# A change to a kernel

A Trainium2 kernel in raw Bass for eight cores. Each change is traced through the code before it is run; then its result is given, and at the end why.

## The inputs

From the reference program:

~~~python
kernel_name = 'mk_dlrm_tower_d1_rec_r8_55c258'
~~~

The reference program's inputs, by name, type and shape, before any split over the cores:

~~~text
r_dense_features: float32 [2048, 128]
ids: int32 [2048, 26]
tbl_0: float32 [12500, 128]
tbl_1: float32 [1250, 128]
tbl_2: float32 [1000, 128]
tbl_3: float32 [12500, 128]
tbl_4: float32 [1250, 128]
tbl_5: float32 [1250, 128]
tbl_6: float32 [1000, 128]
tbl_7: float32 [125000, 128]
tbl_8: float32 [1000, 128]
tbl_9: float32 [1000, 128]
tbl_10: float32 [12500, 128]
tbl_11: float32 [1000, 128]
tbl_12: float32 [1250, 128]
tbl_13: float32 [1000, 128]
tbl_14: float32 [12500, 128]
tbl_15: float32 [1000, 128]
tbl_16: float32 [1250, 128]
tbl_17: float32 [1000, 128]
tbl_18: float32 [12500, 128]
tbl_19: float32 [1000, 128]
tbl_20: float32 [1000, 128]
tbl_21: float32 [12500, 128]
tbl_22: float32 [12500, 128]
tbl_23: float32 [12500, 128]
tbl_24: float32 [1250, 128]
tbl_25: float32 [1250, 128]
W_top1: float32 [607, 512]
b_top1: float32 [512]
W_top2: float32 [512, 256]
b_top2: float32 [256]
W_top3: float32 [256, 1]
~~~

## The kernel

This version passes the check below. Lines that stand in the diff are not repeated here, as marked.

~~~python
import concourse.bass as bass
from concourse import mybir
from contextlib import ExitStack
F32 = mybir.dt.float32
F32R = mybir.dt.float32r
I32 = mybir.dt.int32
ALU = mybir.AluOpType
ACT = mybir.ActivationFunctionType
CORES = 8
BATCH = 2048
P = 128
ROWS = BATCH // CORES
TILES = ROWS // P
TABLES = 26
# ... lines 15 to 31 stand in the diff
COLS = 7
BLOCK = 64
BLOCKS = ROWS // BLOCK
BLOCKS_OF_TILE = P // BLOCK
PER_BLOCK = len(GATHERED) * BLOCK // P
QUAD = 4
QUADS = -(-PER_BLOCK // QUAD)
GATHER_FEATURES = P // BLOCK
GROUP = P // STRIP
SEQ = BLOCK // GROUP
# ... lines 42 to 50 stand in the diff
            return ctx.enter_context(nc.sbuf_tensor(name, shape, dt))
        def pb(name, shape):
# ... lines 53 to 61 stand in the diff
        raw = sb("raw", [P, RAW, SEL, P])
        table_lo = sb("table_lo", [P, HELD, PARTED, P], F32R)
        table_hi = sb("table_hi", [P, HELD, PARTED, P], F32R)
        sel_rows = sb("sel_rows", [SEL, ROWS + SEL], I32)
# ... lines 66 to 80 stand in the diff
        h2 = sb("h2", [P, K2, ROWS])
        y_sb = sb("y_sb", [1, ROWS])
        blank = sb("blank", [P, P], F32R)
        blank_out = sb("blank_out", [P, 1])
        ps = [pb(f"ps{i}", [P, 2, 4 * P]) for i in range(3)]
        ps_t = [pb(f"ps_t{i}", [P, QUAD, P]) for i in range(QUADS)]
        def pair_bank(k):
# ... lines 88 to 95 stand in the diff
            return slice(P * u, P * (u + 1))
# ... lines 97 to 104 stand in the diff
        padded = sem("padded")
        row_idx_ready = sem("row_idx_ready")
        first_row_ready = sem("first_row_ready")
        sel_rows_ready = sem("sel_rows_ready")
        ids_spread = sem("ids_spread")
        act_idx_ready = sem("act_idx_ready")
        dve_idx_ready = sem("dve_idx_ready")
        act_one_hot_ready = sem("act_one_hot_ready")
        dve_one_hot_ready = sem("dve_one_hot_ready")
# ... lines 114 to 119 stand in the diff
        dve_sel_out = sem("dve_sel_out")
        transposed = sem("transposed")
        act_quads_out = sem("act_quads_out")
        dve_quads_out = sem("dve_quads_out")
        dense_out = sem("dense_out")
        w1_ready = sem("w1_ready")
        gram_ready = sem("gram_ready")
# ... lines 127 to 133 stand in the diff
        layer3 = sem("layer3")
        y_ready = sem("y_ready")
        y_out = sem("y_out")
        def act_quads(k, q):
            return QUADS * k + q + 1 if k < BLOCKS_OF_TILE else QUADS * BLOCKS_OF_TILE + k - BLOCKS_OF_TILE + q
        def dve_quads(k):
            return k - BLOCKS_OF_TILE + 1
        def gathers_of(q):
            return range(QUAD * q, min(QUAD * (q + 1), PER_BLOCK))
        def quad_slots(k, q):
            first = 1 + SEL + GATHER_FEATURES * QUAD * q
            last = first + GATHER_FEATURES * len(gathers_of(q))
# ... lines 146 to 153 stand in the diff
            return pair_bank(k).rearrange("p (f n) -> p f n", n=ROWS)[:, :, samples.start:samples.stop]
        def strip(i):
            return slice(STRIP * i, STRIP * (i + 1))
        def own_products(k, i, j):
            first = SLOTS * (i % 2) + COLS * j
            places = ps[k % 2][strip(i), :, 0:SEQ // 2 * PAIR_COLS].rearrange("a b (q m) -> a b q m", m=PAIR_COLS)
            return places[:, :, :, first:first + COLS].rearrange("a b q c -> a c b q")
        def product_strip(k, i, j):
            first = BLOCK * k + SEQ * i
            return products[strip(j), :, first:first + SEQ].rearrange("a c (b q) -> a c b q", b=2)
        ACT_STRIPS, DVE_STRIPS = range(0, GROUP // 2), range(GROUP // 2, GROUP)
        block = ctx.enter_context(nc.Block())
# ... lines 166 to 183 stand in the diff
        @block.gpsimd
        def _(pool):
            def gather(k, g):
                at = PER_BLOCK * k + g
                pool.indirect_dma_start(
                    rows[:, k, g, :], None, joined_table,
                    bass.IndirectOffsetOnAxis(row_idx[:, at:at + 1], 0)).then_inc(gathered[k][g // QUAD], 16)
            def pad_et(k, g):
                samples = slice(BLOCK * k + BLOCK * g // PER_BLOCK, BLOCK * k + BLOCK * (g + 1) // PER_BLOCK)
                pool.memset(et[:, samples, FEATS:STRIP], 0.0).then_inc(padded, 1)
# ... lines 194 to 201 stand in the diff
        def _(pe):
            def spread_ids(k):
                for i in range(2):
# ... lines 205 to 214 stand in the diff
                        pe.wait_ge(act_one_hot_ready, s + 1)
                    if 2 * k >= PARTED:
                        pe.wait_ge(chunks_in[s], 16)
                        for f in (2 * k, 2 * k + 1):
# ... lines 219 to 233 stand in the diff
                    pe.wait_ge(act_quads_out, act_quads(k - 1, q))
                elif k > BLOCKS_OF_TILE and q == 0:
                    pe.wait_ge(dve_quads_out, dve_quads(k - 1))
                elif k > BLOCKS_OF_TILE:
                    pe.wait_ge(act_quads_out, act_quads(k - 1, q))
                for g in gathers_of(q):
                    last = nc.tensor.transpose(ps_t[q][:, g - QUAD * q, :], rows[:, k, g, :], ident)
                last.then_inc(transposed, 1)
            def gram(k):
                if k == 0:
                    pe.wait_ge(dense_out, 1)
# ... lines 245 to 251 stand in the diff
                if k >= BLOCKS_OF_TILE:
                    pe.wait_ge(dve_quads_out, dve_quads(k))
                if k >= 2:
                    pe.wait_ge(act_products, k - 1)
                    pe.wait_ge(dve_products, k - 1)
                for q in range(SEQ):
                    for p in range(2):
                        first = BLOCK * k + 2 * SEQ * p + 2 * q
                        both = et[:, first:first + 2, :]
                        place = slice(q % (SEQ // 2) * PAIR_COLS, (q % (SEQ // 2) + 1) * PAIR_COLS)
# ... lines 262 to 292 stand in the diff
                if u == 0:
                    pe.wait_ge(dve_quads_out, dve_quads(BLOCKS - 1))
                else:
                    pe.wait_ge(y_ready, u)
                for k, h2_ready in enumerate((act_h2_ready, dve_h2_ready)):
                    pe.wait_ge(h2_ready, u + 1)
                    last = nc.tensor.matmul(y_bank(u), w3_sb[:, k:k + 1], h2[:, k, tile(u)], start=(k == 0), stop=(k == K2 - 1))
                last.then_inc(layer3, 1)
            def keep_warm(count):
                zeros_moving = blank.rearrange("p (o b) -> p o b", o=1).broadcast_to([P, 4, P])
                for _ in range(count):
                    nc.tensor.matmul(ps_t[0][:, :, :], blank[:, :], zeros_moving, start=True, stop=True)
            pe.wait_ge(zeros, 1)
            keep_warm(5)
# ... lines 307 to 339 stand in the diff
        def _(act):
# ... lines 341 to 353 stand in the diff
                    act.wait_ge(consts_in, 16)
                    act.wait_ge(act_idx_ready, len(ACT_SHIFTS))
                else:
                    act.wait_ge(act_one_hot_ready, s)
                if s >= HOTS:
                    act.wait_ge(stepped, s - HOTS + 1)
                nc.scalar.activation(squares[:, :], pair_idx(k), ACT.Square, bias=minus_chunk[:, s:s + 1]).then_inc(squares_ready, 1)
                act.wait_ge(squares_ready, s + 1)
                nc.scalar.activation(one_hot[:, s % HOTS, 2 * k:2 * k + 2, :].rearrange("p f n -> p (f n)"), squares[:, :],
                                     ACT.Relu, bias=1.0, scale=-1.0).then_inc(act_one_hot_ready, 1)
            def keep_selected(k, samples):
                act.wait_ge(selected[k], 1)
                nc.scalar.copy(sel_slots(k, samples), sel_sums(k, samples)).then_inc(act_sel_out, 1)
            def keep_dense():
                act.wait_ge(dense_in, 16)
                nc.scalar.copy(et[:, :, 0].rearrange("a (m q i) -> a m i q", q=SEQ, i=2),
                               dense[:, :].rearrange("a (m i q) -> a m i q", i=2, q=SEQ)).then_inc(dense_out, 1)
            def keep_quad(k, q):
                act.wait_ge(transposed, QUADS * k + q + 1)
                nc.scalar.copy(quad_slots(k, q), quad_features(q)).then_inc(act_quads_out, 1)
            def keep_products(k):
                act.wait_ge(gram_ready, k + 1)
                for i in ACT_STRIPS:
                    for j in range(GROUP):
# ... lines 378 to 424 stand in the diff
                elif s == 0:
# ... lines 426 to 440 stand in the diff
            def keep_quad(k, q):
                dve.wait_ge(transposed, QUADS * k + q + 1)
                nc.vector.tensor_copy(quad_slots(k, q), quad_features(q)).then_inc(dve_quads_out, 1)
            def keep_products(k):
                dve.wait_ge(gram_ready, k + 1)
                for i in DVE_STRIPS:
# ... lines 447 to 484 stand in the diff
    import concourse.bacc as bacc
    from concourse.bass_utils import run_bass_kernel_spmd
    nc = bacc.Bacc("TRN2", target_bir_lowering=False, num_devices=1)
    w_top1 = np.asarray(inputs["W_top1"])
    a, b = np.triu_indices(FEATS, k=1)
    slot = np.argsort(SLOT_FEATURES)
    low, high = np.minimum(slot[a], slot[b]), np.maximum(slot[a], slot[b])
    w_pairs = np.zeros((P, COLS, H1), w_top1.dtype)
# ... lines 493 to 532 stand in the diff
~~~

## The check

Each version is built for the chip and then run in the instruction-level simulator with its race detector on. The run must end, and the outputs must be finite and agree with the reference within bounds. A version can fail by a data race, a semaphore race, a deadlock, NaN or inf, wrong values, a read of memory that it has not written, or a refusal by the build. The simulator fills memory that was never written with NaN and refuses most reads of bytes that still belong to an earlier tile.

## Change 1, to the kernel above

~~~diff
--- before.py
+++ after.py
@@ -15,17 +15,22 @@
 FEATS = TABLES + 1
 SIZES = [12500, 1250, 1000, 12500, 1250, 1250, 1000, 125000, 1000, 1000, 12500, 1000, 1250,
          1000, 12500, 1000, 1250, 1000, 12500, 1000, 1000, 12500, 12500, 12500, 1250, 1250]
-SELECTED = [t for t in range(TABLES) if SIZES[t] <= 8 * P]
+EIGHTS = [t for t in range(TABLES) if SIZES[t] <= 8 * P]
+TENS = [t for t in range(TABLES) if 8 * P < SIZES[t] <= 10 * P][:2]
+SELECTED = TENS + EIGHTS
 GATHERED = [t for t in range(TABLES) if t not in SELECTED]
 SEL = len(SELECTED)
 PAIRS = SEL // 2
 CHUNKS = [-(-SIZES[t] // P) for t in SELECTED]
-STEPS = [(c, sum(c < n for n in CHUNKS)) for c in list(range(min(CHUNKS), max(CHUNKS))) + list(range(min(CHUNKS)))]
+STEPS = min(CHUNKS)
+EXTRA = max(CHUNKS) - STEPS
+LARGE = len(TENS)
 WHOLE = 2
 PARTED = SEL - WHOLE
-RAW, HELD, HOTS = 4, 3, 3
-PIECE = 640
+RAW, HELD, HOTS = 4, 2, 3
 DVE_PAIRS = PAIRS - 1
+SECOND_LOT = 2
+LOTS = 2
 SLOT_FEATURES = [0] + [1 + t for t in SELECTED + GATHERED]
 SLOTS = 28
 STRIP = 32
@@ -42,9 +47,8 @@
 PAIR_COLS = 2 * SLOTS
 H1, H2 = 512, 256
 K1, K2 = H1 // P, H2 // P
-W1_STEPS = COLS + 2
-W_PIECE = 512
-def dlrm(nc, x, ids, sel_ids, joined_table, chunks, consts, weights, y):
+W_PIECE = 1536
+def dlrm(nc, x, ids, sel_ids, joined_table, chunks, extra, consts, dense_weights, weights, y):
     ctx = ExitStack()
     with ctx:
         def sb(name, shape, dt=F32):
@@ -53,9 +57,9 @@
             return ctx.enter_context(nc.psum_tensor(name, shape, F32))
         def sem(name):
             return ctx.enter_context(nc.semaphore(name))
-        idx = sb("idx", [P, 1 + 2 * BLOCKS * PER_BLOCK], I32)
-        base_idx = idx[:, 1:].rearrange("p (i g) -> p i g", i=2)
-        first_row = sb("first_row", [P, 1])
+        idx = sb("idx", [P, 2 + 2 * BLOCKS * PER_BLOCK], I32)
+        base_idx = idx[:, 2:].rearrange("p (i g) -> p i g", i=2)
+        first_rows = sb("first_rows", [P, 2])
         row_idx = sb("row_idx", [P, BLOCKS * PER_BLOCK], I32)
         rows = sb("rows", [P, BLOCKS, PER_BLOCK, P])
         et = sb("et", [P, ROWS, STRIP])
@@ -66,15 +70,20 @@
         sel_rows_r = sb("sel_rows_r", [SEL, ROWS + SEL], F32R)
         sel_idx = sb("sel_idx", [P, SEL, ROWS])
         one_hot = sb("one_hot", [P, HOTS, SEL, ROWS], F32R)
+        raw_extra = sb("raw_extra", [P, EXTRA, LARGE, P])
+        extra_lo = sb("extra_lo", [P, EXTRA, LARGE, P], F32R)
+        extra_hi = sb("extra_hi", [P, EXTRA, LARGE, P], F32R)
+        extra_hot = sb("extra_hot", [P, EXTRA, LARGE, ROWS], F32R)
         squares = sb("squares", [P, 2 * ROWS])
-        consts_sb = sb("consts_sb", [P, P + CHUNKS[0] + K1 + 2 * K2])
+        consts_sb = sb("consts_sb", [P, P + STEPS + K1 + 2 * K2])
         ident = consts_sb[:, 0:P]
-        minus_chunk = consts_sb[:, P:P + CHUNKS[0]]
-        b1_sb, b2_sb, w3_sb = (consts_sb[:, P + CHUNKS[0] + first:P + CHUNKS[0] + last]
+        minus_chunk = consts_sb[:, P:P + STEPS]
+        b1_sb, b2_sb, w3_sb = (consts_sb[:, P + STEPS + first:P + STEPS + last]
                                for first, last in ((0, K1), (K1, K1 + K2), (K1 + K2, K1 + 2 * K2)))
-        w_sb = sb("w_sb", [P, W1_STEPS * H1 + K1 * H2])
-        w1 = w_sb[:, 0:W1_STEPS * H1].rearrange("p (c n) -> p c n", n=H1)
-        w2_sb = w_sb[:, W1_STEPS * H1:W1_STEPS * H1 + K1 * H2].rearrange("p (k n) -> p k n", n=H2)
+        w_dense = sb("w_dense", [P, 2, H1])
+        w_rest = sb("w_rest", [P, COLS * H1 + K1 * H2])
+        w1 = w_rest[:, 0:COLS * H1].rearrange("p (c n) -> p c n", n=H1)
+        w2_sb = w_rest[:, COLS * H1:COLS * H1 + K1 * H2].rearrange("p (k n) -> p k n", n=H2)
         dense = sb("dense", [P, ROWS])
         products = sb("products", [P, COLS, ROWS])
         h1 = sb("h1", [P, K1, ROWS])
@@ -88,8 +97,15 @@
             return ps[k // 2][:, k % 2, :]
         def table_sums(f):
             return pair_bank(f // 2)[:, ROWS * (f % 2):ROWS * (f % 2 + 1)]
-        def layer_bank(h):
-            return ps[2][:, h % 2, 0:P]
+        def first_layer(u, h):
+            return ps[2][:, u, P * h:P * h + P]
+        def second_layer(u, h):
+            return ps[u][:, h, 0:P]
+        def first_row(k):
+            kind = int(2 * k < LARGE)
+            return first_rows[:, kind:kind + 1]
+        def lots_done(s):
+            return LOTS + s
         def y_bank(u):
             return ps_t[0][0:1, u, :]
         def tile(u):
@@ -97,8 +113,10 @@
         idx_in = sem("idx_in")
         sel_rows_in = sem("sel_rows_in")
         consts_in = sem("consts_in")
-        chunks_in = [sem(f"chunks_in{s}") for s in range(len(STEPS))]
+        chunks_in = [sem(f"chunks_in{s}") for s in range(STEPS)]
+        extra_in = sem("extra_in")
         dense_in = sem("dense_in")
+        dense_weights_in = sem("dense_weights_in")
         weights_in = sem("weights_in")
         gathered = [[sem(f"gathered{k}_{q}") for q in range(QUADS)] for k in range(BLOCKS)]
         zeros = sem("zeros")
@@ -114,6 +132,9 @@
         squares_ready = sem("squares_ready")
         hi_ready = sem("hi_ready")
         lo_ready = sem("lo_ready")
+        extra_hi_ready = sem("extra_hi_ready")
+        extra_lo_ready = sem("extra_lo_ready")
+        extra_hot_ready = sem("extra_hot_ready")
         stepped = sem("stepped")
         selected = [sem(f"selected{k}") for k in range(PAIRS)]
         act_sel_out = sem("act_sel_out")
@@ -127,7 +148,8 @@
         act_products = sem("act_products")
         dve_products = sem("dve_products")
         layer1 = sem("layer1")
-        h1_ready = sem("h1_ready")
+        act_h1_ready = sem("act_h1_ready")
+        dve_h1_ready = sem("dve_h1_ready")
         layer2 = sem("layer2")
         act_h2_ready = sem("act_h2_ready")
         dve_h2_ready = sem("dve_h2_ready")
@@ -146,8 +168,10 @@
             return et[:, BLOCK * k:BLOCK * (k + 1), first:last].rearrange("p n f -> p f n")
         def quad_features(q):
             return ps_t[q][:, 0:len(gathers_of(q)), :].rearrange("p g (i n) -> p (g i) n", n=BLOCK)
-        ACT_PARTS = [(k, range(0, ROWS)) for k in (PAIRS - 1, 0, 1)]
-        DVE_PARTS = [(k, range(P * u, P * (u + 1))) for u in range(TILES) for k in range(2, PAIRS - 1)]
+        FIRST_TILE, SECOND_TILE, BOTH = range(0, P), range(P, ROWS), range(0, ROWS)
+        ACT_PARTS = [(5, BOTH), (2, BOTH), (1, BOTH)]
+        DVE_PARTS = [(4, BOTH), (3, FIRST_TILE), (0, FIRST_TILE), (0, SECOND_TILE), (3, SECOND_TILE)]
+        LAST_ORDER = (5, 4, 2, 3, 1, 0)
         def sel_slots(k, samples):
             return et[:, samples.start:samples.stop, 1 + 2 * k:3 + 2 * k].rearrange("p n f -> p f n")
         def sel_sums(k, samples):
@@ -166,18 +190,16 @@
         @block.sync
         def _(sp):
             sp.dma_start(idx[:, :], ids).then_inc(idx_in, 16)
-            sp.dma_start(sel_rows[:, :], sel_ids).then_inc(sel_rows_in, 16)
-            for s, (c, count) in enumerate(STEPS):
+            for s in range(STEPS):
                 if s >= RAW:
                     sp.wait_ge(stepped, s - RAW + 1)
-                pieces = raw[:, s % RAW, 0:count, :].rearrange("p f d -> p (f d)")
-                sp.dma_start(pieces.rearrange("p (i e) -> p i e", i=chunks[s].shape[0]),
-                             chunks[s].rearrange("i p e -> p i e")).then_inc(chunks_in[s], 16)
-                if s == 0:
-                    sp.dma_start(consts_sb[:, :], consts).then_inc(consts_in, 16)
-                elif s == RAW - 1:
+                sp.dma_start(raw[:, s % RAW, :, :].rearrange("p f d -> p (f d)"), chunks[s]).then_inc(chunks_in[s], 16)
+                if s == RAW - 1:
                     sp.dma_start(dense[:, :], x).then_inc(dense_in, 16)
-            sp.dma_start(w_sb.rearrange("p (i e) -> p i e", e=W_PIECE), weights.rearrange("i p e -> p i e")).then_inc(weights_in, 16)
+                    sp.dma_start(raw_extra.rearrange("p c f d -> p (c f d)"), extra).then_inc(extra_in, 16)
+                elif s == RAW:
+                    sp.dma_start(w_dense.rearrange("p c n -> p (c n)"), dense_weights).then_inc(dense_weights_in, 16)
+            sp.dma_start(w_rest.rearrange("p (i e) -> p i e", e=W_PIECE), weights.rearrange("i p e -> p i e")).then_inc(weights_in, 16)
             sp.wait_ge(y_ready, TILES)
             sp.dma_start(y.rearrange("b o -> o b"), y_sb[:, :]).then_inc(y_out, 16)
             sp.wait_ge(y_out, 16)
@@ -194,8 +216,9 @@
             pool.wait_ge(row_idx_ready, 1)
             for k in range(BLOCKS):
                 for g in range(PER_BLOCK):
-                    if PER_BLOCK * k + g > 0:
-                        pool.wait_ge(padded, PER_BLOCK * k + g)
+                    n = PER_BLOCK * k + g
+                    if n > 0:
+                        pool.wait_ge(padded, n)
                     gather(k, g)
                     pad_et(k, g)
         @block.tensor
@@ -205,10 +228,12 @@
                     last = nc.tensor.matmul(table_sums(2 * k + i), sel_rows_r[:, ROWS + 2 * k + i:ROWS + 2 * k + i + 1].broadcast_to([SEL, P]),
                                             sel_rows_r[:, 0:ROWS], start=True, stop=True)
                 last.then_inc(ids_spread, 1)
+            def split_products(f, hi, lo, hots, opens, ends):
+                nc.tensor.matmul(table_sums(f), hi, hots, start=(opens and f % 2 == 0), stop=False)
+                return nc.tensor.matmul(table_sums(f), lo, hots, start=False, stop=(ends and f % 2 == 1))
             def select(s):
-                ends = s == len(STEPS) - 1
-                pe.wait_ge(lo_ready, s + 1)
-                for k in [PAIRS - 1] + list(range(PAIRS - 1)) if ends else range(PAIRS):
+                ends = s == STEPS - 1
+                for k in LAST_ORDER if ends else [PAIRS - 1] + list(range(PAIRS - 1)):
                     if k < DVE_PAIRS:
                         pe.wait_ge(dve_one_hot_ready, DVE_PAIRS * s + k + 1)
                     else:
@@ -219,15 +244,21 @@
                             last = nc.tensor.matmul(table_sums(f), raw[:, s % RAW, f, :], one_hot[:, s % HOTS, f, :].bitcast(F32),
                                                     start=(s == 0 and f % 2 == 0), stop=(ends and f % 2 == 1))
                     else:
+                        pe.wait_ge(lo_ready, 1 if s == 0 and k < SECOND_LOT else lots_done(s))
                         for f in (2 * k, 2 * k + 1):
-                            nc.tensor.matmul(table_sums(f), table_hi[:, s % HELD, f, :], one_hot[:, s % HOTS, f, :],
-                                             start=(s == 0 and f % 2 == 0), stop=False)
-                            last = nc.tensor.matmul(table_sums(f), table_lo[:, s % HELD, f, :], one_hot[:, s % HOTS, f, :],
-                                                    start=False, stop=(ends and f % 2 == 1))
-                    if ends:
+                            last = split_products(f, table_hi[:, s % HELD, f, :], table_lo[:, s % HELD, f, :],
+                                                  one_hot[:, s % HOTS, f, :], s == 0, ends and f >= LARGE)
+                    if ends and 2 * k >= LARGE:
                         last.then_inc(selected[k], 1)
                 if not ends:
                     last.then_inc(stepped, 1)
+            def select_extra():
+                pe.wait_ge(extra_lo_ready, 1)
+                for c in range(EXTRA):
+                    pe.wait_ge(extra_hot_ready, c + 1)
+                    for f in range(LARGE):
+                        last = split_products(f, extra_hi[:, c, f, :], extra_lo[:, c, f, :], extra_hot[:, c, f, :], False, c == EXTRA - 1)
+                last.then_inc(selected[0], 1)
             def transpose_quad(k, q):
                 pe.wait_ge(gathered[k][q], 16 * len(gathers_of(q)))
                 if 1 <= k <= BLOCKS_OF_TILE:
@@ -245,7 +276,7 @@
                 pe.wait_ge(padded, PER_BLOCK * (k + 1))
                 if k == 0:
                     pe.wait_ge(act_sel_out, len(ACT_PARTS))
-                    pe.wait_ge(dve_sel_out, len(DVE_PARTS) // TILES)
+                    pe.wait_ge(dve_sel_out, len(DVE_PARTS) - 1)
                 elif k == 1:
                     pe.wait_ge(dve_sel_out, len(DVE_PARTS))
                 pe.wait_ge(act_quads_out, act_quads(k, QUADS - 1))
@@ -262,31 +293,34 @@
                         last = nc.tensor.matmul(ps[k % 2][2 * STRIP * p:2 * STRIP * (p + 1), q // (SEQ // 2), place],
                                                 both.rearrange("a n s -> a (n s)"), both[:, :, 0:SLOTS], start=True, stop=True)
                 last.then_inc(gram_ready, 1)
+            def layer_1_dense():
+                pe.wait_ge(act_sel_out, 1)
+                pe.wait_ge(dve_sel_out, 1)
+                pe.wait_ge(w1_ready, 1)
+                for h in range(K1):
+                    for u in range(TILES):
+                        nc.tensor.matmul(first_layer(u, h), w_dense[:, 0, P * h:P * h + P], dense[:, tile(u)], start=(h == 0), stop=False)
             def layer_1(u, h):
                 if u == 0 and h == 0:
                     pe.wait_ge(weights_in, 16)
-                    pe.wait_ge(w1_ready, 1)
-                elif h == 0:
-                    pe.wait_ge(act_h2_ready, u)
-                elif h == 1 and u > 0:
-                    pe.wait_ge(dve_h2_ready, u)
-                elif h >= 2:
-                    pe.wait_ge(h1_ready, K1 * u + h - 1)
-                nc.tensor.matmul(layer_bank(h), w1[:, COLS, P * h:P * h + P], dense[:, tile(u)], start=True, stop=False)
                 if h == 0:
                     pe.wait_ge(act_products, BLOCKS_OF_TILE * (u + 1))
                     pe.wait_ge(dve_products, BLOCKS_OF_TILE * (u + 1))
                 for c in range(COLS):
-                    last = nc.tensor.matmul(layer_bank(h), w1[:, c, P * h:P * h + P], products[:, c, tile(u)],
-                                            start=False, stop=(c == COLS - 1))
-                last.then_inc(layer1, 1)
+                    last = nc.tensor.matmul(first_layer(u, h), w1[:, c, P * h:P * h + P], products[:, c, tile(u)],
+                                            start=False, stop=(h == K1 - 1 and c == COLS - 1))
+                if h == K1 - 1:
+                    last.then_inc(layer1, 1)
             def layer_2(u):
+                pe.wait_ge(act_products, BLOCKS_OF_TILE + u + 1)
+                pe.wait_ge(dve_products, BLOCKS_OF_TILE + u + 1)
                 for h in range(K2):
-                    pe.wait_ge(h1_ready, K1 * u + 3 + h)
                     for k in range(K1):
-                        if h == 0 and k == K1 - 1:
-                            pe.wait_ge(h1_ready, K1 * u + K1)
-                        last = nc.tensor.matmul(layer_bank(h), w2_sb[:, k, P * h:P * h + P], h1[:, k, tile(u)],
+                        if h == 0 and k % 2 == 0:
+                            pe.wait_ge(act_h1_ready, K1 // 2 * u + k // 2 + 1)
+                        elif h == 0:
+                            pe.wait_ge(dve_h1_ready, K1 // 2 * u + k // 2 + 1)
+                        last = nc.tensor.matmul(second_layer(u, h), w2_sb[:, k, P * h:P * h + P], h1[:, k, tile(u)],
                                                 start=(k == 0), stop=(k == K1 - 1))
                     last.then_inc(layer2, 1)
             def layer_3(u):
@@ -307,33 +341,36 @@
             pe.wait_ge(sel_rows_ready, 1)
             for k in range(PAIRS):
                 spread_ids(k)
-            keep_warm(5)
-            for s in range(len(STEPS)):
+            keep_warm(4)
+            for s in range(STEPS):
                 select(s)
-                if s in (2, 3):
-                    transpose_quad(0, s - 2)
-                elif s in (5, 6):
-                    transpose_quad(1, s - 5)
+                if s in (1, 2):
+                    transpose_quad(0, s - 1)
+                elif s in (4, 5):
+                    transpose_quad(1, s - 4)
+            select_extra()
+            transpose_quad(2, 0)
+            layer_1_dense()
+            transpose_quad(2, 1)
             gram(0)
             gram(1)
-            transpose_quad(2, 0)
-            transpose_quad(2, 1)
+            gram(2)
+            transpose_quad(3, 0)
             layer_1(0, 0)
-            gram(2)
+            transpose_quad(3, 1)
             layer_1(0, 1)
-            transpose_quad(3, 0)
+            gram(3)
             layer_1(0, 2)
             layer_1(0, 3)
-            transpose_quad(3, 1)
-            gram(3)
-            layer_2(0)
-            layer_3(0)
             for h in range(K1):
                 layer_1(1, h)
+            layer_2(0)
             layer_2(1)
+            layer_3(0)
             layer_3(1)
-        DVE_SHIFTS = (1, 2, 3)
-        ACT_SHIFTS = [k for k in range(PAIRS) if k not in DVE_SHIFTS]
+        DVE_SHIFTS = (1, 3)
+        ACT_SHIFTS = (0, 2, 4, PAIRS - 1)
+        FIRST_LOTS = (slice(0, 2 * SECOND_LOT), slice(2 * SECOND_LOT, PARTED))
         def pair_idx(k):
             return sel_idx[:, 2 * k:2 * k + 2, :].rearrange("p f n -> p (f n)")
         @block.scalar
@@ -341,13 +378,18 @@
             def shift_ids(k):
                 act.wait_ge(ids_spread, k + 1)
                 act.wait_ge(first_row_ready, 1)
-                nc.scalar.activation(pair_idx(k), pair_bank(k), ACT.Identity, bias=first_row[:, :]).then_inc(act_idx_ready, 1)
+                nc.scalar.activation(pair_idx(k), pair_bank(k), ACT.Identity, bias=first_row(k)).then_inc(act_idx_ready, 1)
+            def round_lot(lot):
+                act.wait_ge(chunks_in[0], 16)
+                nc.scalar.copy(table_hi[:, 0, lot, :], raw[:, 0, lot, :]).then_inc(hi_ready, 1)
             def round_tables(s):
-                count = min(STEPS[s][1], PARTED)
                 act.wait_ge(chunks_in[s], 16)
                 if s >= HELD:
                     act.wait_ge(stepped, s - HELD + 1)
-                nc.scalar.copy(table_hi[:, s % HELD, 0:count, :], raw[:, s % RAW, 0:count, :]).then_inc(hi_ready, 1)
+                nc.scalar.copy(table_hi[:, s % HELD, :, :], raw[:, s % RAW, 0:PARTED, :]).then_inc(hi_ready, 1)
+            def round_extra():
+                act.wait_ge(extra_in, 16)
+                nc.scalar.copy(extra_hi[:, :, :, :], raw_extra[:, :, :, :]).then_inc(extra_hi_ready, 1)
             def make_one_hots(s):
                 k = PAIRS - 1
                 if s == 0:
@@ -378,47 +420,51 @@
                         last = nc.scalar.copy(product_strip(k, i, j), own_products(k, i, j))
                 last.then_inc(act_products, 1)
             def relu_1(u, h):
-                act.wait_ge(layer1, K1 * u + h + 1)
-                nc.scalar.activation(h1[:, h, tile(u)], layer_bank(h), ACT.Relu, bias=b1_sb[:, h:h + 1]).then_inc(h1_ready, 1)
+                act.wait_ge(layer1, u + 1)
+                nc.scalar.activation(h1[:, h, tile(u)], first_layer(u, h), ACT.Relu, bias=b1_sb[:, h:h + 1]).then_inc(act_h1_ready, 1)
             def relu_2(u):
                 act.wait_ge(layer2, K2 * u + 1)
-                nc.scalar.activation(h2[:, 0, tile(u)], layer_bank(0), ACT.Relu, bias=b2_sb[:, 0:1]).then_inc(act_h2_ready, 1)
+                nc.scalar.activation(h2[:, 0, tile(u)], second_layer(u, 0), ACT.Relu, bias=b2_sb[:, 0:1]).then_inc(act_h2_ready, 1)
+            act.dma_start(sel_rows[:, :], sel_ids).then_inc(sel_rows_in, 16)
+            act.dma_start(consts_sb[:, :], consts).then_inc(consts_in, 16)
             act.wait_ge(zeros, 1)
             nc.scalar.activation(blank_out[:, :], blank[:, 0:1].bitcast(F32), ACT.Relu)
-            shift_ids(0)
-            round_tables(0)
-            shift_ids(PAIRS - 1)
-            for s in range(len(STEPS)):
+            for k in ACT_SHIFTS:
+                shift_ids(k)
+            make_one_hots(0)
+            for lot in FIRST_LOTS:
+                round_lot(lot)
+            round_tables(1)
+            for s in range(1, STEPS):
                 make_one_hots(s)
-                if s + 1 < len(STEPS):
+                if s + 1 < STEPS:
                     round_tables(s + 1)
                 if s == 1:
                     keep_dense()
-                elif s in (3, 4):
-                    keep_quad(0, s - 3)
-                elif s in (6, 7):
-                    keep_quad(1, s - 6)
+                elif s == 4:
+                    round_extra()
+                if s in (2, 3):
+                    keep_quad(0, s - 2)
+                elif s in (5, 6):
+                    keep_quad(1, s - 5)
             for k, samples in ACT_PARTS:
                 keep_selected(k, samples)
+            keep_quad(2, 1)
             keep_products(0)
             keep_products(1)
-            keep_quad(2, 1)
-            relu_1(0, 0)
             keep_products(2)
-            relu_1(0, 1)
-            relu_1(0, 2)
-            relu_1(0, 3)
             keep_quad(3, 1)
             keep_products(3)
+            for u in range(TILES):
+                for h in range(0, K1, 2):
+                    relu_1(u, h)
             relu_2(0)
-            for h in range(K1):
-                relu_1(1, h)
             relu_2(1)
         @block.vector
         def _(dve):
             def shift_ids(k):
                 dve.wait_ge(ids_spread, k + 1)
-                nc.vector.tensor_scalar(pair_idx(k), pair_bank(k), first_row[:, :], None, ALU.add).then_inc(dve_idx_ready, 1)
+                nc.vector.tensor_scalar(pair_idx(k), pair_bank(k), first_row(k), None, ALU.add).then_inc(dve_idx_ready, 1)
             def make_one_hots(s, k):
                 if s == 0 and k in DVE_SHIFTS:
                     dve.wait_ge(dve_idx_ready, DVE_SHIFTS.index(k) + 1)
@@ -426,15 +472,28 @@
                     dve.wait_ge(act_idx_ready, ACT_SHIFTS.index(k) + 1)
                 if s >= HOTS and k == 0:
                     dve.wait_ge(stepped, s - HOTS + 1)
-                nc.vector.tensor_scalar(one_hot[:, s % HOTS, 2 * k:2 * k + 2, :], sel_idx[:, 2 * k:2 * k + 2, :], float(STEPS[s][0]),
+                nc.vector.tensor_scalar(one_hot[:, s % HOTS, 2 * k:2 * k + 2, :], sel_idx[:, 2 * k:2 * k + 2, :], float(s),
                                         None, ALU.is_equal).then_inc(dve_one_hot_ready, 1)
+            def rest_of_lot(n, lot):
+                dve.wait_ge(hi_ready, n + 1)
+                nc.vector.tensor_tensor(table_lo[:, 0, lot, :], raw[:, 0, lot, :], table_hi[:, 0, lot, :].bitcast(F32),
+                                        ALU.subtract).then_inc(lo_ready, 1)
             def rest_of_tables(s):
-                count = min(STEPS[s][1], PARTED)
-                dve.wait_ge(hi_ready, s + 1)
+                dve.wait_ge(hi_ready, lots_done(s))
                 if s >= HELD:
                     dve.wait_ge(stepped, s - HELD + 1)
-                nc.vector.tensor_tensor(table_lo[:, s % HELD, 0:count, :], raw[:, s % RAW, 0:count, :],
-                                        table_hi[:, s % HELD, 0:count, :].bitcast(F32), ALU.subtract).then_inc(lo_ready, 1)
+                nc.vector.tensor_tensor(table_lo[:, s % HELD, :, :], raw[:, s % RAW, 0:PARTED, :],
+                                        table_hi[:, s % HELD, :, :].bitcast(F32), ALU.subtract).then_inc(lo_ready, 1)
+            def rest_of_extra():
+                dve.wait_ge(extra_hi_ready, 1)
+                nc.vector.tensor_tensor(extra_lo[:, :, :, :], raw_extra[:, :, :, :], extra_hi[:, :, :, :].bitcast(F32),
+                                        ALU.subtract).then_inc(extra_lo_ready, 1)
+            def make_extra_one_hots(c):
+                nc.vector.tensor_scalar(extra_hot[:, c, :, :], sel_idx[:, 0:LARGE, :], float(STEPS + c), None,
+                                        ALU.is_equal).then_inc(extra_hot_ready, 1)
+            def add_dense_weights():
+                dve.wait_ge(dense_weights_in, 16)
+                nc.vector.tensor_tensor(w_dense[:, 0, :], w_dense[:, 0, :], w_dense[:, 1, :], ALU.add).then_inc(w1_ready, 1)
             def keep_selected(k, samples):
                 dve.wait_ge(selected[k], 1)
                 nc.vector.tensor_copy(sel_slots(k, samples), sel_sums(k, samples)).then_inc(dve_sel_out, 1)
@@ -447,38 +506,55 @@
                     for j in range(GROUP):
                         last = nc.vector.tensor_copy(product_strip(k, i, j), own_products(k, i, j))
                 last.then_inc(dve_products, 1)
+            def relu_1(u, h):
+                dve.wait_ge(layer1, u + 1)
+                nc.vector.tensor_scalar(h1[:, h, tile(u)], first_layer(u, h), b1_sb[:, h:h + 1], 0.0, ALU.add, ALU.max).then_inc(dve_h1_ready, 1)
             def relu_2(u):
                 dve.wait_ge(layer2, K2 * (u + 1))
-                nc.vector.tensor_scalar(h2[:, 1, tile(u)], layer_bank(1), b2_sb[:, 1:2], 0.0, ALU.add, ALU.max).then_inc(dve_h2_ready, 1)
+                nc.vector.tensor_scalar(h2[:, 1, tile(u)], second_layer(u, 1), b2_sb[:, 1:2], 0.0, ALU.add, ALU.max).then_inc(dve_h2_ready, 1)
             def keep_y(u):
                 dve.wait_ge(layer3, u + 1)
                 nc.vector.tensor_copy(y_sb[:, tile(u)], y_bank(u)).then_inc(y_ready, 1)
             nc.vector.memset(blank[:, :].bitcast(F32), 0.0).then_inc(zeros, 1)
             dve.wait_ge(idx_in, 16)
             nc.vector.tensor_tensor(row_idx[:, :], base_idx[:, 0, :], base_idx[:, 1, :], ALU.add).then_inc(row_idx_ready, 1)
-            nc.vector.tensor_copy(first_row[:, :], idx[:, 0:1]).then_inc(first_row_ready, 1)
+            nc.vector.tensor_copy(first_rows[:, :], idx[:, 0:2]).then_inc(first_row_ready, 1)
             dve.wait_ge(sel_rows_in, 16)
             nc.vector.tensor_copy(sel_rows_r[:, :], sel_rows[:, :]).then_inc(sel_rows_ready, 1)
             dve.wait_ge(first_row_ready, 1)
             for k in DVE_SHIFTS:
                 shift_ids(k)
-            for s in range(len(STEPS)):
+            for k in range(DVE_PAIRS):
+                make_one_hots(0, k)
+            make_one_hots(1, 0)
+            make_one_hots(1, 1)
+            for n, lot in enumerate(FIRST_LOTS):
+                rest_of_lot(n, lot)
+            for k in range(2, DVE_PAIRS):
+                make_one_hots(1, k)
+            rest_of_tables(1)
+            for s in range(2, STEPS):
                 rest_of_tables(s)
                 for k in range(DVE_PAIRS):
                     make_one_hots(s, k)
+            rest_of_extra()
+            for c in range(EXTRA):
+                make_extra_one_hots(c)
+            add_dense_weights()
             for k, samples in DVE_PARTS:
                 keep_selected(k, samples)
-            dve.wait_ge(weights_in, 16)
-            nc.vector.tensor_tensor(w1[:, COLS, :], w1[:, COLS, :], w1[:, COLS + 1, :], ALU.add).then_inc(w1_ready, 1)
+            keep_quad(2, 0)
             keep_products(0)
             keep_products(1)
-            keep_quad(2, 0)
             keep_products(2)
             keep_quad(3, 0)
             keep_products(3)
+            for u in range(TILES):
+                for h in range(1, K1, 2):
+                    relu_1(u, h)
             relu_2(0)
+            relu_2(1)
             keep_y(0)
-            relu_2(1)
             keep_y(1)
 def kernel(**inputs):
     import numpy as np
@@ -493,40 +569,40 @@
     w_pairs[STRIP * (high // COLS) + low, high % COLS] = w_top1[P:P + len(a)]
     w_dense = np.stack([w_top1[0:P], w_top1[P + len(a):]], axis=1)
     w_top2 = np.asarray(inputs["W_top2"]).reshape(K1, P, H2).swapaxes(0, 1)
-    weights = np.concatenate([part.reshape(P, -1) for part in (w_pairs, w_dense, w_top2)], axis=1)
+    weights = np.concatenate([part.reshape(P, -1) for part in (w_pairs, w_top2)], axis=1)
     weights = weights.reshape(P, -1, W_PIECE).swapaxes(0, 1)
     p = np.arange(P)
     small = [np.asarray(inputs[n]).reshape(-1, P).T for n in ("b_top1", "b_top2", "W_top3")]
-    consts = np.concatenate([np.eye(P), np.tile(-np.arange(CHUNKS[0]), (P, 1)), *small], axis=1).astype(np.float32)
+    consts = np.concatenate([np.eye(P), np.tile(-np.arange(STEPS), (P, 1)), *small], axis=1).astype(np.float32)
     def to_gather(per_row):
         per = per_row.reshape(BLOCKS, BLOCK, PER_BLOCK, 2).transpose(3, 1, 0, 2)
         return np.ascontiguousarray(per.reshape(P, BLOCKS * PER_BLOCK))
     starts = np.cumsum([0] + [SIZES[t] for t in GATHERED[:-1]])
     bases = to_gather(np.tile(starts, (ROWS, 1)).astype(np.int32))
-    shared = {"weights": weights, "consts": consts,
+    shared = {"weights": weights, "dense_weights": w_dense.reshape(P, -1), "consts": consts,
               "joined": np.concatenate([np.asarray(inputs[f"tbl_{t}"]) for t in GATHERED], axis=0)}
     tables = []
     for f in range(SEL):
         padded = np.zeros((CHUNKS[f] * P, P), w_top1.dtype)
         padded[:SIZES[SELECTED[f]]] = np.asarray(inputs[f"tbl_{SELECTED[f]}"])
         tables.append(padded.reshape(P, CHUNKS[f], P))
-    for s, (c, count) in enumerate(STEPS):
-        chunk = np.stack([tables[f][:, c] for f in range(count)], axis=1).reshape(P, -1)
-        shared[f"chunk_{s}"] = chunk.reshape(P, -1, min(PIECE, chunk.shape[1])).swapaxes(0, 1)
+    for s in range(STEPS):
+        shared[f"chunk_{s}"] = np.stack([table[:, s] for table in tables], axis=1).reshape(P, -1)
+    shared["extra"] = np.stack([table[:, STEPS:] for table in tables[:LARGE]], axis=2).reshape(P, -1)
     shared = {k: np.ascontiguousarray(v) for k, v in shared.items()}
     ids, x = np.asarray(inputs["ids"]), np.asarray(inputs["r_dense_features"])
     cores = []
     for c in range(CORES):
         mine = slice(ROWS * c, ROWS * (c + 1))
         x_mine = x[mine].reshape(2 * BLOCKS, SEQ, 2, P).transpose(3, 0, 2, 1).reshape(P, ROWS)
-        to_index = [-CHUNKS[0] * p[:, None].astype(np.int32), to_gather(ids[mine][:, GATHERED]), bases]
+        to_index = [*(-n * p[:, None].astype(np.int32) for n in (STEPS, max(CHUNKS))), to_gather(ids[mine][:, GATHERED]), bases]
         by_table = [ids[mine][:, SELECTED].T, np.eye(SEL, dtype=np.int32)]
         cores.append({"x": np.ascontiguousarray(x_mine), "ids": np.concatenate(to_index, axis=1),
                       "sel_ids": np.concatenate(by_table, axis=1), **shared})
     ap = {k: nc.dram_tensor(k, v.shape, mybir.dt.from_np(v.dtype), kind="ExternalInput").ap() for k, v in cores[0].items()}
     y = nc.dram_tensor("y", (ROWS, 1), F32, kind="ExternalOutput").ap()
-    dlrm(nc, ap["x"], ap["ids"], ap["sel_ids"], ap["joined"], [ap[f"chunk_{s}"] for s in range(len(STEPS))],
-         ap["consts"], ap["weights"], y)
+    dlrm(nc, ap["x"], ap["ids"], ap["sel_ids"], ap["joined"], [ap[f"chunk_{s}"] for s in range(STEPS)],
+         ap["extra"], ap["consts"], ap["dense_weights"], ap["weights"], y)
     results = run_bass_kernel_spmd(nc, cores, core_ids=list(range(CORES))).results
     places = np.concatenate([r["y"] for r in results], axis=0)
     return np.ascontiguousarray(places.reshape(-1, 2, SEQ).swapaxes(1, 2).reshape(BATCH, 1))
~~~

### Trace

1. Hunks in order.
- Constants: SELECTED becomes TENS + EIGHTS. STEPS becomes a number. EXTRA, LARGE, HELD 3→2, SECOND_LOT and LOTS appear.
- Buffers: `first_rows`, `raw_extra`, `extra_lo`, `extra_hi`, `extra_hot`, `w_dense`, `w_rest`.
- PSUM: `first_layer(u,h)` is in ps[2] bank u, `second_layer(u,h)` in ps[u] bank h.
- Semaphores: extra_in, dense_weights_in, extra_*_ready; h1_ready is split in two.
- SP and ACT queues: DMAs move, and chunks become [P,1536].
- PE: split lots, LAST_ORDER, `select_extra`, `layer_1_dense`, a new tail order.
- ACT and DVE: lots, extra work, ReLU 1 shared between them.
- Host: extra, dense_weights, two index columns.

2. Sizes. Ten tables are ≤1024 rows, and TENS = [1, 4]. So SEL=12, PAIRS=6, GATHERED=14, PER_BLOCK=7, QUADS=2, CHUNKS=[10,10,8,...], STEPS=8, EXTRA=2, LARGE=2, PARTED=10. Quads hold 4 and 3 gathers. Slots run 1..12 selected, 13..20 and 21..26 gathered, and the pad is 27..31. Pad samples run from 64g//7 to 64(g+1)//7 and end at 64, so a block is covered.

3. Space, in bytes per partition: et 32768, one_hot 36864, raw 24576, tables 20480, w_rest 18432, rows 14336, sel_idx 12288, extra buffers 10240, products 7168, and the rest about 18000. That is near 195000 of about 212992. PSUM is 6 + 2 = 8 banks, and pair 5 falls in ps[2] bank 1. It fits.

4. Host layouts. `extra` is stacked (P, 2, LARGE, P) and matches "p c f d". `chunk_s` is (P, 12, P). idx columns are -8p and -10p; `first_row(0)` takes column 1 (-10p) and the others column 0, which matches `reshape(P, CHUNKS[f], P)`. Weights have 4608 columns = 3·1536. All shapes agree.

5. Does the slot logic hold with HELD=2? `round_tables(2)` writes slot 0 after stepped≥1, which select(0) raises. `round_tables(7)` waits for stepped≥6, raised by select(5), the previous reader of slot 1. `rest_of_tables` has the same wait. Raw slot 0 at s=4 waits for stepped≥1. hi_ready goes 1, 2 (lots), then 3 for table 1, equal to `lots_done(1)`; lo_ready follows it. For s=0, k<2 the count 1 covers f 0..3, exactly the first lot. Closed.

6. One-hots. DVE counts (0,0..4)=1..5, (1,0),(1,1)=6,7, (1,2..4)=8..10. PE waits for 5s+k+1, consistent. Pairs 0, 2 and 4 wait for act_idx_ready 1, 2, 3; pairs 1 and 3 wait for dve_idx_ready 1, 2. The extra one-hots compare pair 0 with 8 and 9.

7. Accumulation in pair 0. The bank opens at s=0, f=0. Table 1 overwrites where bits are clear. `ends and f >= LARGE` withholds its stop, and `select_extra` ends it at c=1, f=1 and increments selected[0]. No other start touches that bank between. Good.

8. Deadlock in the steps? ACT at s=2 waits in `keep_quad(0,0)` for transposed≥1, issued after select(1), whose inputs all precede it. At s=3 `round_tables(4)` needs stepped≥3, that is select(2), fed by earlier ACT work. At s=6 `round_tables(7)` needs select(5), and `keep_quad(1,1)` needs transposed 4, issued after it. No cycle.

9. `layer_1_dense` waits for act_sel_out≥1 (pair 5 copied) and dve_sel_out≥1 (pair 4 copied), which frees both ps[2] banks. w1_ready orders w_dense. `dense` is ordered because ACT waited for dense_in before its first sel increment. start is only at h=0 for each u, so it clears the bank's bits once; h=1..3 overwrite and `layer_1` accumulates. gram and layer_2 use ps[0] and ps[1], so the partial sums survive.

10. Gram. gram(0) waits for ACT 3 and DVE 4: the DVE part missing is (3, SECOND_TILE), in ps[1] bank 1 and et samples 128..255, while gram(0) writes ps[0] and reads samples 0..63. gram(1) waits for 5. gram(2) waits for products≥1, act_quads 5 and dve_quads 1; both quads precede keep_products in their queues. gram(3) needs 6 and 2. transposed runs 5, 6, 7, 8 in PE order. ACT and DVE read the gram banks in strips 0,1 and 2,3, different quadrants.

11. Tail. layer_2(0) needs products≥3, so ps[0] was read out; layer_2(1) needs 4. h1 waits are 1, 1, 2, 2 and 3, 3, 4, 4. relu_1(1) needs layer1≥2, which PE issues before layer_2(0). relu_2 reads bank 0 on ACT and bank 1 on DVE. layer_3(1) waits for y_ready≥1. No deadlock, and values agree.

12. Do ACT and DVE meet in a bank in ReLU 1? ACT runs h=0,2 and DVE h=1,3, both after `wait_ge(layer1, u + 1)`, reading `ps[2][:, u, P * h:P * h + P]`. For u=0, ACT reads columns 0..127 and DVE columns 128..255 of one 2 KiB bank, on all 128 partitions. No semaphore passes between them before the reads. Both arrive from `keep_products(3)` or are released together by the same layer1 increment; for u=1 both usually sit waiting for that increment. The old code kept all of ReLU 1 on ACT. The Trainium skill's PSUM page says two engines on one bank × quadrant collide, reads against reads and disjoint columns included. Nothing printed closes this.

13. Weighing. Slots, counts, flags, layouts and queue orders all close. What remains is the unordered ACT/DVE pair on the ps[2] banks in `relu_1`, a bank conflict under the hardware rule. No bytes overlap, so a detector that compares only bytes, or ignores two reads, would let it through. The forecast is a PSUM bank conflict, with sizeable doubt about whether read against read is reported.

Verdict before the run: it fails with a data race (chance of passing: 46 in 100).

### Result

The version failed with a data race.

~~~text
PsumBankConflict: PSUM bank conflict (core 0): Activation READ(ps2) and the earlier DVE READ(ps2) both use PSUM bank 4, partitions 0-31, and nothing orders them: the earlier instruction is DVE instruction #100 and engine Activation is only synchronized with DVE instructions through #90.
Prior Instruction I-1116 : DVE TensorScalarPtr wait:S[layer1]>=1 out=[dt.float32@h1_set+768:[[1024, 128], [1, 128]]] in=[dt.float32@ps2_set+384:[[1024, 128], [1, 128]], dt.float32@consts_sb_set+139:[[144, 128], [1, 1]], 0] op0=AluOpType.add reverse0=False op1=AluOpType.max reverse1=False apply_transpose=False is_tensor_scalar_addr=False is_scalar_tensor_tensor=False is_tensor_tensor_scan=False negate_second_output=False  update:S[dve_h1_ready]++1
Current Instruction I-959 : ACT Activation wait:S[layer1]>=1 out=[dt.float32@h1_set:[[1024, 128], [1, 128]]] in=[dt.float32@ps2_set:[[1024, 128], [1, 128]], dt.float32@consts_sb_set+136:[[144, 128], [1, 1]], 1, 0] func=ActivationFunctionType.Relu  update:S[act_h1_ready]++1
~~~

## Trying a fix

Step 12 found it. The current ACT read at `ps2_set` offset 0 is h=0, u=0; the earlier DVE #100 at `ps2_set+384` (`h1_set+768`) is h=3, u=0. Both use bank 4, and ACT knows DVE only through #90. `relu_1` needs an ACT-to-DVE wait for each tile.

~~~diff
--- before.py
+++ after.py
@@ -509,4 +509,5 @@
             def relu_1(u, h):
                 dve.wait_ge(layer1, u + 1)
+                dve.wait_ge(act_h1_ready, K1 // 2 * (u + 1))
                 nc.vector.tensor_scalar(h1[:, h, tile(u)], first_layer(u, h), b1_sb[:, h:h + 1], 0.0, ALU.add, ALU.max).then_inc(dve_h1_ready, 1)
             def relu_2(u):
~~~

DVE enters bank 4 after act_h1_ready reaches 2 and bank 5 after it reaches 4, so both ACT reads of each bank are complete. ACT may read bank 5 while DVE reads bank 4. ACT's ReLU 1 waits for no DVE ReLU, so the wait adds no cycle, and later increments follow the counted ones on ACT. Layer 2 uses separate banks for the two readers. The remaining risk is a second fault hidden by this one. Chance of passing: 88 in 100.

The patched version passed the check.

The run confirms that the added wait cures the conflict in both tiles, in the simulator; the patched version was not run on a chip. ReLU 1 stays shared, but ACT and DVE no longer overlap within one tile. The cause says `relu_1` "needs an ACT-to-DVE wait". It needs some order within each bank: the opposite direction, or one engine for all four h, would give it too. The printed code shows no other place to mend.

## Why change 1 failed

The deciding rule is the one on the Trainium skill's PSUM page: two engines may not use one PSUM bank on the same 32 partitions at once, even when both only read. Before change 1 these lines were protected because ACT alone ran `relu_1`.

A chip would be harmed when the reads overlap: the page records wrong data and status 1004 for such ScalarE and VectorE reads.

The trace in hindsight. Step 12 decided it. It used h = 0 and h = 1 as its example, while the message names h = 0 and h = 3; the cause is the same.

Step 13's doubt, whether the detector reports two reads of disjoint bytes, is settled: it does. The patched version keeps the lots, `select_extra`, `layer_1_dense` and the split `h1` waits, so its pass supports steps 5 to 11 in the simulator.

To carry over. When a change splits the readout of PSUM results between ScalarE and VectorE, work out the bank and the 32-partition quadrants of each half. Disjoint columns or a shared wait on the matmul's semaphore do not separate two reads of one bank on the same quadrant.
